# A change to a kernel

A Trainium2 kernel in raw Bass. Each change is traced through the code before it is run; then its result is given, and at the end why.

## The inputs

The reference program's inputs, by name, type and shape:

~~~text
x: float32 [128, 64, 128]
ctx_1024: float32 [128, 64, 128]
mask_BxSxS2_ik1: int32 [128, 64, 64]
L0_attn_Wq: float32 [128, 128]
L0_attn_Wk: float32 [128, 128]
L0_attn_Wv: float32 [128, 128]
L0_attn_Wo: float32 [128, 128]
L0_attn_norm_const: float32 [1, 16, 1, 1]
L0_xattn_Wq: float32 [128, 128]
L0_xattn_bq: float32 [128]
L0_xattn_Wk: float32 [128, 128]
L0_xattn_bk: float32 [128]
L0_xattn_Wv: float32 [128, 128]
L0_xattn_bv: float32 [128]
L0_xattn_Wo: float32 [128, 128]
L0_xattn_bo: float32 [128]
L0_ffn_w1: float32 [512, 128]
L0_ffn_conv_w: float32 [512, 1, 3]
L0_ffn_conv_b: float32 [512]
L0_ffn_w2: float32 [128, 512]
L1_attn_W_qkv: float32 [128, 384]
L1_attn_b_qkv: float32 [384]
L1_attn_A_qkv: float32 [128, 8]
L1_attn_B_qkv: float32 [8, 384]
L1_attn_W_proj: float32 [128, 128]
L1_attn_b_proj: float32 [128]
L1_attn_A_proj: float32 [128, 8]
L1_attn_B_proj: float32 [8, 128]
L1_xattn_Wq: float32 [16, 128, 8]
L1_xattn_Wk: float32 [16, 128, 8]
L1_xattn_Wv: float32 [16, 128, 8]
L1_xattn_Wu: float32 [128, 128]
L1_xattn_bu: float32 [128]
L1_ffn_router_w: float32 [128, 8]
L1_ffn_router_b: float32 [8]
L1_ffn_w1: float32 [8, 128, 1024]
L1_ffn_w2: float32 [8, 512, 128]
~~~

## The kernel

This version passes the check below. Parts that the changes do not touch are left out, as marked.

~~~python
from contextlib import ExitStack
from dataclasses import dataclass
import numpy as np
import concourse.bass as bass
from concourse import mybir
F32 = mybir.dt.float32
BF16 = mybir.dt.bfloat16
I32 = mybir.dt.int32
ALU = mybir.AluOpType
ACT = mybir.ActivationFunctionType
AX = mybir.AxisListType
P = 128
D = 128
S = 64
# ... lines 15 to 22 stand in the diff
F = 512
FC = F // P
X_FIRST = 8
CONV_BANK = 3
BSTEP = 32
BROWS = 2 * BSTEP + 1
E = 8
# ... lines 30 to 33 left out
C_ID, C_BLK, C_TRI, C_ONES, C_QM, C_KM, C_VM, C_IOTA = 0, 128, 256, 384, 512, 514, 522, 524
# ... lines 35 to 43 left out
GROUP = 8
XRING = 8
WRING = 4
TOTALS = 13
NO_TOKEN = 2.0 ** 20
def constants():
    c = np.zeros((P, C_N), np.float32)
    p = np.arange(P)
    c[:, C_ID:C_ID + P] = np.eye(P)
    c[:, C_BLK:C_BLK + P] = (p[:, None] // HD) == (p[None, :] // HD)
# ... lines 54 to 60 stand in the diff
    return c
class Core:
    def __init__(self, nc, nt):
        self.nc, self.nt, self.held = nc, nt, []
    def sem(self, name):
        self.held.append(self.nc.alloc_semaphore(name=name))
        return self.held[-1]
# ... lines 68 to 72 left out
def wait(eng, sem, value):
    if isinstance(value, int) and value <= 0:
        return
    eng.wait_ge(sem, value)
def pipeline(eng, nt, lead, body, unroll=1):
# ... lines 78 to 85 left out
def pipeline_pairs(eng, nt, lead, body, unroll=4):
# ... lines 87 to 94 left out
def pipeline_ring(eng, nt, lead, body, ring=RING):
# ... lines 96 to 103 left out
def pipeline_groups(eng, nt, lead, first, trail, body, group=GROUP):
# ... lines 105 to 114 left out
class Raw:
    def __init__(self, nc, ctx):
        def sb(name, shape, dt=F32):
            return ctx.enter_context(nc.sbuf_tensor(name, shape, dt))
# ... lines 119 to 173 left out
def prepare_linear(nc, k, a):
    with ExitStack() as ctx:
        def sb(name, shape, dt=F32):
            return ctx.enter_context(nc.sbuf_tensor(name, shape, dt))
# ... lines 178 to 218 left out
def prepare(nc, k, a):
    with ExitStack() as ctx:
        def sb(name, shape, dt=F32):
            return ctx.enter_context(nc.sbuf_tensor(name, shape, dt))
# ... lines 223 to 236 left out
        with nc.Block() as block:
# ... lines 238 to 251 left out
            def _(pe):
                pe.wait_ge(raw.loaded, raw.count)
                ident = k.const[:, C_ID:C_ID + P]
# ... lines 255 to 261 left out
                nc.tensor.matmul(pst[:, 6, 0:2], k.const[:, C_ONES:C_ONES + P], asum[:, :], start=True, stop=True).then_inc(s["total"], 1)
# ... lines 263 to 282 left out
            def _(dve):
                step = [0]
                order = k.sem("prep_dve_order")
# ... lines 286 to 337 left out
def layernorm_scale(nc, dve, k, n, ln, out, r=None, ready=None):
# ... lines 339 to 348 left out
def linear_attention(nc, k, a):
    with ExitStack() as ctx:
        def sb(name, shape, dt=F32):
            return ctx.enter_context(nc.sbuf_tensor("lin_" + name, shape, dt))
        def ps(name, w=512):
            return ctx.enter_context(nc.psum_tensor("lin_ps_" + name, [P, w], F32))
        ln = layernorm_memory(nc, k, ctx, "lin")
        xn = [sb(f"xn{i}", [P, D]) for i in range(2)]
# ... lines 357 to 363 left out
        at = sb("at", [P, P])
        ps_qkv = [ps("qkv0"), ps("qkv1")]
        ps_xt, ps_kv, ps_qt, ps_at, ps_y = (ps(n) for n in ("xt", "kv", "qt", "at", "y"))
# ... lines 367 to 369 left out
        nt = k.nt
        ident = k.const[:, C_ID:C_ID + P]
        def live(n):
            return not isinstance(n, int) or 0 <= n < nt
        with nc.Block() as block:
# ... lines 375 to 378 left out
            def _(dve):
# ... lines 380 to 387 left out
                def body(t, q):
# ... lines 389 to 412 left out
                    if live(t):
                        dve.wait_ge(s["y_done"], t + 1)
                        xs = k.x[:, col(t), :].rearrange("p a d -> p (a d)")
                        nc.vector.tensor_tensor(xs, xs, ps_y[:, 0:D], ALU.add).then_inc(s["x_done"], 1)
# ... lines 417 to 470 left out
            def _(pe):
                def body(t, q):
# ... lines 473 to 476 left out
                    if live(t + 2):
# ... lines 478 to 483 left out
                        nc.tensor.transpose(ps_qt[:, 0:P], qk[q][:, 0:D], ident).then_inc(s["kv_done"], 1)
                    if live(t + 4):
                        pe.wait_ge(s["xt_sb"], t + 5)
                        wait(pe, s["v_sb"], 2 * t + 6)
                        nc.tensor.matmul(ps_qkv[q][:, 0:3 * D], xt[q][:, :], k.w_lin[:, :], start=True, stop=True).then_inc(s["qkv_done"], 1)
                    if live(t):
                        pe.wait_ge(s["at_sb"], t + 1)
                        wait(pe, s["x_done"], t)
                        nc.tensor.matmul(ps_y[:, 0:D], at[:, :], k.w_lin_o[:, :], start=True, stop=True).then_inc(s["y_done"], 1)
# ... lines 493 to 516 left out
def softmax_attention(nc, k, tag, segs, after, between):
    with ExitStack() as ctx:
        def sb(name, shape, dt=F32):
            return ctx.enter_context(nc.sbuf_tensor(f"{tag}_{name}", shape, dt))
        def ps(name, w=512):
            return ctx.enter_context(nc.psum_tensor(f"{tag}_ps_{name}", [P, w], F32))
        ln = layernorm_memory(nc, k, ctx, tag)
        nt = k.nt
        last_seg = segs[-1]
        off = nt * (len(segs) - 1)
        total = nt * len(segs)
        cross, masked, route = last_seg.ctx_in is not None, last_seg.mask_in is not None, last_seg.route
        ctx_in, mask_in = last_seg.ctx_in, last_seg.mask_in
        xn = sb("xn", [P, D])
# ... lines 531 to 541 stand in the diff
        pt = sb("pt", [P, 1024])
        mx = sb("mx", [P, 16])
        ri = sb("ri", [P, NPAIR, 2])
        on = sb("on", [P, NPAIR, 2, HD])
        ot = sb("ot", [P, P])
        if masked:
            mi = sb("mi", [P, 2, S], I32)
            mb = sb("mb", [P, 2, S], BF16)
            twice = sb("twice", [P, 2, S], BF16)
        if route:
            xn2 = sb("route_xn", [P, D])
# ... lines 553 to 556 left out
            lg, lgb, eq, df, ex, cand, iota8, r1 = (sb("route_" + n, [P, GROUP, E]) for n in (
                "lg", "lgb", "eq", "df", "ex", "cand", "iota", "r1"))
            hotb = sb("route_hot", [P, GROUP, E], BF16)
            hs = sb("route_hot_sum", [P, E], BF16)
            trib = sb("route_tri", [P, 2, P], BF16)
            mx8, idx8, sm8, gate8, posf = (sb("route_" + n, [P, GROUP]) for n in ("mx", "idx", "sm", "gate", "posf"))
            rk = sb("route_rank", [P, GROUP * E + E])
            base, base0, cnt, ends, onee = (sb("route_" + n, [P, E]) for n in ("base", "base0", "cnt", "ends", "one"))
# ... lines 565 to 573 stand in the diff
                 "rstats", "rmv", "rve", "rpow", "rprod", "rshift", "rtail", "rxn", "rt_done", "l_done", "lg_sb", "order",
                 "ex_out", "ranks", "rk_sb", "scattered", "totals"] * route + ["ctx_in"] * cross + ["mask_in", "mb"] * masked
# ... lines 576 to 582 stand in the diff
            return t // nt if seg is None else seg
        def at(t, seg):
            return segs[number(t, seg)]
        def tile_of(t, seg):
            return t - nt * (min(max(t // nt, 0), len(segs) - 1) if seg is None else seg)
        def routed(t, seg):
            return route and (0 <= t - off < nt if seg is None else seg == len(segs) - 1)
        def grouped(t, seg):
            return route and (t - off >= GROUP + 2 if seg is None else seg == len(segs) - 1)
        def run(eng, body, middle, trail=GROUP - 1):
# ... lines 593 to 609 left out
            with eng.Fori(0, turns) as turn:
                for u in range(RING):
                    middle(turn * RING + (1 + u), (1 + u) % RING)
            for t in range(1 + RING * turns, nt - 6):
                middle(t, t % RING)
            for i in range(6):
                middle(nt - 6 + i, (nt - 6 + i) % RING)
                some(nt - 6 + i, nt - 5 + i, (nt, total))
            some(nt, nt + 3, (nt, total))
# ... lines 619 to 625 stand in the diff
                    if not isinstance(t, int) or 0 <= t + 5 < nt:
                        if not isinstance(t, int) or t + 5 > 0:
                            wait(sp, s["t_done"], t + before + 5)
                        elif before:
                            sp.wait_ge(s["t_done"], first)
                        sp.dma_start(cn[:, :], ctx_in[col(t + 5), :, :].rearrange("a p d -> p (a d)")).then_inc(s["ctx_in"], 16)
                    if masked and (not isinstance(t, int) or 0 <= t + 4 < nt):
                        wait(sp, s["mb"], t + 4)
# ... lines 634 to 640 left out
            def _(dve):
# ... lines 642 to 656 left out
                if masked:
                    for h2 in range(2):
                        rows = slice(S * h2, S * h2 + S)
                        nc.vector.tensor_copy(twice[rows, :, :], k.const[rows, C_ID + S * h2:C_ID + S * h2 + S].unsqueeze(1)
                                              .broadcast_to([S, 2, S]))
                if route:
# ... lines 663 to 667 left out
                    nc.vector.tensor_scalar(base0[:, :], k.const[:, C_IOTA:C_IOTA + E], float(REGION), None, ALU.mult)
                    nc.vector.tensor_scalar(base[:, :], k.const[:, C_IOTA:C_IOTA + E], float(REGION), None,
                                            ALU.mult).then_inc(s["consts"], 1)
                    dve.wait_ge(s["consts"], 3)
                mid.constants()
                def over(ap):
                    return ap.unsqueeze(2).broadcast_to([P, GROUP, E])
                def body(t, r, g, seg, span):
                    def live(x):
# ... lines 677 to 693 stand in the diff
                        o = ps_o[:, 0:NPAIR * 2 * VW].rearrange("p (g b c) -> p g b c", g=NPAIR, b=2)
                        nc.vector.reciprocal(ri[:, :, :], o[:, :, :, VW - 1]).then_inc(s["ri_done"], 1)
                    if live(t + 6):
                        if isinstance(t, int) and t in (nt - 6, nt + 1) and span[0] == nt:
                            dve.wait_ge(mid.s["x_done"], min(t, nt))
                        if isinstance(t, int) and t in (off - 6, off + 1):
                            dve.wait_ge(s["x_done"], t)
# ... lines 701 to 705 left out
                    if routed(t - 1, seg):
                        dve.wait_ge(s["rstats"], n)
                        wait(dve, s["rxn"], n - 2)
                    if live(t):
                        dve.wait_ge(s["ri_done"], t + 1)
                        wait(dve, s["ot_done"], t)
                        for h2 in range(2):
                            for b in range(2):
                                rows = slice(S * h2, S * h2 + S)
# ... lines 715 to 720 left out
                    if routed(t - 1, seg):
                        nc.vector.bn_aggr(mv2[(r + 1) % 2][:, :], rst[:, :]).then_inc(s["rmv"], 1)
                    if live(t + 3):
                        largest(0)
                        largest(1)
                        subtract(0)
                        subtract(1)
                    if live(t):
# ... lines 729 to 740 stand in the diff
                    if grouped(t, seg):
                        def after(n):
                            dve.wait_ge(s["order"], 16 * (g - 1) + n)
                        if r == 3:
                            dve.wait_ge(s["lg_sb"], g)
                            nc.vector.tensor_tensor(lgb[:, :, :], lg[:, :, :], k.router_b[:, :].unsqueeze(1).broadcast_to([P, GROUP, E]),
                                                    ALU.add).then_inc(s["order"], 1)
                            after(1)
                            nc.vector.tensor_reduce(mx8[:, :], lgb[:, :, :], axis=AX.X, op=ALU.max).then_inc(s["order"], 1)
                            after(2)
                            nc.vector.tensor_tensor(eq[:, :, :], lgb[:, :, :], over(mx8[:, :]), ALU.is_equal).then_inc(s["order"], 1)
                            nc.vector.tensor_tensor(df[:, :, :], lgb[:, :, :], over(mx8[:, :]), ALU.subtract).then_inc(s["order"], 1)
                        if r == 4:
                            after(4)
                            nc.vector.scalar_tensor_tensor(
                                cand[:, :, :].rearrange("p a e -> p (a e)"), eq[:, :, :].rearrange("p a e -> p (a e)"), -float(E),
                                iota8[:, :, :].rearrange("p a e -> p (a e)"), ALU.mult, ALU.add).then_inc(s["order"], 1)
                            after(5)
                            nc.vector.tensor_reduce(idx8[:, :], cand[:, :, :], axis=AX.X, op=ALU.min).then_inc(s["order"], 1)
                            after(6)
                            nc.vector.tensor_tensor(hotb[:, :, :], cand[:, :, :], over(idx8[:, :]), ALU.is_equal).then_inc(s["order"], 1)
                            after(7)
                            with nc.allow_low_precision("counts up to 8 are exact"):
                                nc.vector.tensor_reduce(hs[:, :], hotb[:, :, :].rearrange("p t e -> p e t"), axis=AX.X,
                                                        op=ALU.add).then_inc(s["order"], 1)
                        if r == 5:
                            dve.wait_ge(s["ex_out"], g)
                            nc.vector.tensor_reduce(sm8[:, :], ex[:, :, :], axis=AX.X, op=ALU.add).then_inc(s["order"], 1)
                            after(9)
                            nc.vector.reciprocal(gate8[:, :], sm8[:, :]).then_inc(s["order"], 1)
                        if r == 6:
                            dve.wait_ge(s["rk_sb"], g)
                            nc.vector.tensor_tensor(r1[:, :, :], rk[:, 0:GROUP * E].rearrange("p (t e) -> p t e", e=E),
                                                    base[:, :].unsqueeze(1).broadcast_to([P, GROUP, E]), ALU.add).then_inc(s["order"], 1)
                            after(11)
                            nc.vector.tensor_tensor(r1[:, :, :], r1[:, :, :], hotb[:, :, :], ALU.mult).then_inc(s["order"], 1)
                            nc.vector.tensor_tensor(base[:, :], base[:, :], rk[:, GROUP * E:], ALU.add).then_inc(s["order"], 1)
                            after(13)
                            nc.vector.tensor_reduce(posf[:, :], r1[:, :, :], axis=AX.X, op=ALU.add).then_inc(s["order"], 1)
                            after(14)
                            nc.vector.tensor_copy(k.xr[:, col(8 * (g - 1), GROUP), GATE], gate8[:, :]).then_inc(s["order"], 1)
                            nc.vector.tensor_copy(k.place[:, col(8 * (g - 1), GROUP)], posf[:, :]).then_inc(s["order"], 1)
                run(dve, body, mid.engines["dve"](dve))
                dve.wait_ge(s["x_done"], total)
# ... lines 785 to 808 left out
            def _(pool):
                pool.wait_ge(s["consts"], 3 if route else 2)
                pool.wait_ge(mid.s["consts"], 1)
                if route:
                    pool.wait_ge(k.zeroed, 16)
                def body(t, r, g, seg, span):
                    def live(x):
                        return not isinstance(x, int) or span[0] <= x < span[1]
                    n = t - off
                    if routed(t - 15, seg):
                        m = n - 15
                        pool.wait_ge(s["order"], 16 * (m // GROUP) + 16)
# ... lines 821 to 824 left out
                    if live(t + 6):
                        layernorm_rstd(nc, pool, t + 6, ln)
                        pool.wait_ge(ln["rstd"], t + 7)
                        nc.gpsimd.tensor_tensor(minus[:, 1:2], ln["mv"][:, 0:1], ln["r"][:, :], ALU.mult).then_inc(s["product"], 1)
                        pool.wait_ge(s["product"], t + 7)
                        nc.gpsimd.tensor_tensor(shift[:, :], minus[:, 0:1], minus[:, 1:2], ALU.mult).then_inc(s["shift"], 1)
                    if routed(t - 1, seg):
                        mv, sh = mv2[(r + 1) % 2], shift2[(r + 1) % 2]
                        pool.wait_ge(s["rmv"], n)
                        nc.gpsimd.tensor_tensor(ve2[:, :], mv[:, 1:2], ln["eps"][:, :], ALU.add).then_inc(s["rve"], 1)
                        pool.wait_ge(s["rve"], n)
                        nc.gpsimd.tensor_tensor(mv[:, 1:2], ve2[:, :], ln["half"][:, :], ALU.pow).then_inc(s["rpow"], 1)
                        pool.wait_ge(s["rpow"], n)
                        nc.gpsimd.tensor_tensor(pr2[:, :], mv[:, 0:1], mv[:, 1:2], ALU.mult).then_inc(s["rprod"], 1)
                        nc.gpsimd.tensor_copy(k.xr[:, n - 1, MEAN:RSTD + 1], mv[:, :]).then_inc(s["rtail"], 1)
                        pool.wait_ge(s["rprod"], n)
# ... lines 841 to 851 stand in the diff
                        xs = k.x[:, col(tile_of(t + 4, seg)), :].rearrange("p a d -> p (a d)")
                        nc.gpsimd.tensor_tensor(xs, xs, at(t + 4, seg).bo, ALU.add).then_inc(s["biased"], 1)
                run(pool, body, mid.engines["pool"](pool), 2 * GROUP - 1)
                if route:
                    pool.wait_ge(s["scattered"], 16 * nt)
            @block.scalar
            def _(act):
                act.wait_ge(s["consts"], 3 if route else 2)
                act.wait_ge(mid.s["consts"], 1)
                def body(t, r, g, seg, span):
                    def live(x):
                        return not isinstance(x, int) or span[0] <= x < span[1]
                    n = t - off
                    def exponentials(hf):
# ... lines 866 to 881 stand in the diff
                        k_in = ps_j[:, P:2 * P].rearrange("p (b q) -> p b q", b=2)
                        bias_k = at(t + 4, seg).bias_k
                        if bias_k is None:
# ... lines 885 to 891 stand in the diff
                                                 scale=qmask[:, h2:h2 + 1]).then_inc(s["q_sb"], 1)
                        for b in range(2):
                            rows = slice(S * b, S * b + S)
                            wait(act, s["av_done"], t + 1)
# ... lines 896 to 923 stand in the diff
                    if live(t + 6):
                        act.wait_ge(s["shift"], t + 7)
                        wait(act, s["t_done"], t + 6)
                        nc.scalar.activation(xn[:, :], k.x[:, col(tile_of(t + 6, seg)), :].rearrange("p a d -> p (a d)"), ACT.Identity,
                                             bias=shift[:, 0:1], scale=ln["r"][:, 0:1]).then_inc(ln["normed"], 1)
                    if routed(t - 1, seg):
                        q = (r + 1) % 2
                        nc.scalar.activation(xn2[:, :], k.x[:, col(n - 1), :].rearrange("p a d -> p (a d)"), ACT.Identity,
                                             bias=shift2[q][:, 0:1], scale=mv2[q][:, 1:2]).then_inc(s["rxn"], 1)
                run(act, body, mid.engines["act"](act))
            @block.tensor
            def _(pe):
                pe.wait_ge(s["consts"], 3 if route else 2)
                pe.wait_ge(mid.s["consts"], 1)
                if route:
                    pe.wait_ge(k.expert_weights, 48)
                def body(t, r, g, seg, span):
                    def live(x):
                        return not isinstance(x, int) or span[0] <= x < span[1]
# ... lines 943 to 963 stand in the diff
                        pe.wait_ge(s["q_sb"], 2 * t + 8)
                        wait(pe, s["sub_done"], 2 * t + 6)
# ... lines 966 to 1005 stand in the diff
                        wait(pe, s["v_sb"], 2 * t + 8)
                        nc.tensor.matmul(ps_j[:, P:2 * P], w[:, 1, :], xct[:, kv:kv + P], start=True, stop=True)
# ... lines 1008 to 1054 stand in the diff
    ln = layernorm_memory(nc, k, ctx, "ffn")
    nt = k.nt
    xr, xq, xd = (sb(n, [P, D]) for n in ("xr", "xq", "xd"))
    xn = [sb(f"xn{i}", [P, D]) for i in range(2)]
    shift = sb("ln_shift", [P, 1])
    minus = sb("ln_minus", [P, 2])
    xdt = [sb(f"xdt{i}", [P, 3, 2, S]) for i in range(RING)]
# ... lines 1062 to 1070 left out
    ps_xt, ps_h, ps_y = banks[0], banks[1:3], banks[4]
# ... lines 1072 to 1075 left out
    ident = k.const[:, C_ID:C_ID + P]
    def live(n):
        return not isinstance(n, int) or 0 <= n < nt
# ... lines 1079 to 1086 left out
    def on_dve(dve):
        def body(t, r):
            if isinstance(t, int) and t == -7:
                dve.wait_ge(left["x_done"], nt - 6)
            if isinstance(t, int) and t == 0:
                dve.wait_ge(left["x_done"], nt)
# ... lines 1093 to 1109 left out
            if live(t):
                dve.wait_ge(s["y_done"], t + 1)
                dve.wait_ge(s["r2"], t + 1)
                xs = k.x[:, col(t), :].rearrange("p a d -> p (a d)")
                nc.vector.scalar_tensor_tensor(xs, ps_y[:, 0:D], r2[:, col(t)], xs, ALU.mult, ALU.add).then_inc(s["x_done"], 1)
# ... lines 1115 to 1134 left out
    def on_pool(pool):
        def body(t, r):
            if live(t + 7):
                layernorm_rstd(nc, pool, t + 7, ln)
                pool.wait_ge(ln["rstd"], t + 8)
                nc.gpsimd.tensor_tensor(minus[:, 1:2], ln["mv"][:, 0:1], ln["r"][:, :], ALU.mult).then_inc(s["product"], 1)
                pool.wait_ge(s["product"], t + 8)
                nc.gpsimd.tensor_tensor(shift[:, :], minus[:, 0:1], minus[:, 1:2], ALU.mult).then_inc(s["shift"], 1)
            if live(t + 2):
                pool.wait_ge(s["step1"], t + 3)
                nc.gpsimd.tensor_tensor(r2[:, col(t + 2)], step[1][:, :], k.wscale[:, 1:2], ALU.mult).then_inc(s["r2"], 1)
        return body
    def on_act(act):
        def body(t, r):
            if live(t + 1):
                act.wait_ge(s["gqt_done"], t + 2)
                wait(act, s["y_done"], t + 1)
                nc.scalar.activation(gqt[:, :], ps_gq, ACT.Copy).then_inc(s["gqt_sb"], 1)
# ... lines 1153 to 1157 left out
            if live(t + 7):
                act.wait_ge(s["shift"], t + 8)
                wait(act, s["xr"], t + 6)
                nc.scalar.activation(xn[(r + 1) % 2][:, :], k.x[:, col(t + 7), :].rearrange("p a d -> p (a d)"), ACT.Identity,
                                     bias=shift[:, 0:1], scale=ln["r"][:, 0:1]).then_inc(ln["normed"], 1)
# ... lines 1163 to 1166 left out
            if live(t + 6):
                act.wait_ge(s["xq"], t + 7)
                wait(act, s["xt_done"], t + 6)
                nc.scalar.activation(xd[:, :], xq[:, :], ACT.Copy, scale=step[0][:, 0:1]).then_inc(s["xd"], 1)
            if live(t + 5):
                act.wait_ge(s["xt_done"], t + 6)
                wait(act, s["h_done"], t + 2)
                tokens = ps_xt[:, 0:P].rearrange("p (b q) -> p b q", b=2)
                nc.scalar.activation(xdt[(r + 1) % RING][:, 1, :, :], tokens, ACT.Copy)
                nc.scalar.activation(xdt[(r + 1) % RING][:, 0, :, 1:S], tokens[:, :, 0:S - 1], ACT.Copy)
                nc.scalar.activation(xdt[(r + 1) % RING][:, 2, :, 0:S - 1], tokens[:, :, 1:S], ACT.Copy).then_inc(s["xt_sb"], 1)
        return body
# ... lines 1179 to 1190 stand in the diff
            if isinstance(t, int) and t == 0:
                pe.wait_ge(left["x_done"], nt)
            if live(t):
                pe.wait_ge(s["gqt_sb"], t + 1)
                wait(pe, s["x_done"], t)
                for c in range(FC):
                    last = nc.tensor.matmul(ps_y[:, 0:D], gqt[:, c * P:(c + 1) * P], k.w2t[:, c, :],
                                            start=c == 0, stop=c == FC - 1)
                last.then_inc(s["y_done"], 1)
# ... lines 1200 to 1214 left out
            if live(t + 5):
                pe.wait_ge(s["xd"], t + 6)
                wait(pe, s["xt_sb"], t + 5)
                nc.tensor.transpose(ps_xt[:, 0:P], xd[:, :], ident).then_inc(s["xt_done"], 1)
        return body
    return Between(constants, {"dve": on_dve, "pool": on_pool, "act": on_act, "pe": on_pe}, s)
def experts(nc, k, ctx, block, scattered, totals, banks, out, w1):
    nt = k.nt
    ne = nt + E - 1
    def sb(name, shape, dt=F32):
        return ctx.enter_context(nc.sbuf_tensor("exp_" + name, shape, dt))
    xg = [sb(f"xg{i}", [P, R]) for i in range(XRING)]
    w1b = [sb(f"w1b{i}", [P, 2 * F]) for i in range(WRING)]
    xn = sb("xn", [P, D])
# ... lines 1229 to 1234 left out
    ps_g, ps_u, ps_y, ps_t = banks[0:2], banks[2:4], banks[4:6], banks[6]
# ... lines 1236 to 1240 left out
    def live(n):
        return not isinstance(n, int) or 0 <= n < ne
    @block.sync
    def _(sp):
        sp.wait_ge(totals, TOTALS)
        def weights(t, r, free=0):
            e = sp.value_load(k.owner[0:1, col(t)], min_val=0, max_val=E - 1)
            wait(sp, s["up_done"], free)
            sp.dma_start(w1b[r % WRING][:, :], w1[bass.ds(e, 1), :, :].rearrange("one d f -> d (one f)")
                         ).then_inc(s[f"w_in{r % WRING}"], 16)
# ... lines 1251 to 1326 left out
                nc.tensor.transpose(ps_t[:, 0:P], xn[:, :], k.const[:, C_ID:C_ID + P]).then_inc(s["t_done"], 1)
# ... lines 1328 to 1350 left out
def decoder(nc, a, out):
    nt = a["x"].shape[0] // 2
    with ExitStack() as ctx:
        def sb(name, shape, dt=F32):
            return ctx.enter_context(nc.sbuf_tensor(name, shape, dt))
# ... lines 1356 to 1358 left out
        k.const = sb("const_sb", [P, C_N])
# ... lines 1360 to 1373 left out
        k.router_w = sb("router_w", [P, E])
# ... lines 1375 to 1422 left out
~~~

## The check

Each version is built for the chip and then run in the instruction-level simulator with its race detector on. The run must end, and the outputs must be finite and agree with the reference within bounds. A version can fail by a data race, a semaphore race, a deadlock, NaN or inf, wrong values, a read of memory that it has not written, or a refusal by the build. The simulator fills memory that was never written with NaN and refuses most reads of bytes that still belong to an earlier tile.

## Change 1, to the kernel above

~~~diff
--- before.py
+++ after.py
@@ -15,8 +15,8 @@
 H = 16
 HD = D // H
 NPAIR = H // 2
-NPH = NPAIR // 2
-HALF = P // 2
+QUARTER = P // 4
+NPQ = NPAIR // 4
 RING = 4
 VW = 2 * HD + 1
 VPAD = 96 - 2 * VW
@@ -54,7 +54,7 @@
     c[:, C_TRI:C_TRI + P] = p[:, None] < p[None, :]
     c[:, C_ONES:C_ONES + P] = 1.0
     c[:, C_QM:C_QM + 2] = (p[:, None] // HD % 2 == np.arange(2)[None, :]) * (1.0 / np.sqrt(np.float32(HD)))
-    c[:, C_KM:C_KM + NPH] = p[:, None] // (2 * HD) % NPH == np.arange(NPH)[None, :]
+    c[:, C_KM:C_KM + NPQ] = p[:, None] // (2 * HD) % NPQ == np.arange(NPQ)[None, :]
     c[:, C_VM:C_VM + 2] = (p[:, None] // S) == np.arange(2)[None, :]
     c[:, C_IOTA:C_IOTA + N_IOTA] = np.arange(N_IOTA)[None, :]
     c[:, C_TOKEN:C_TOKEN + N_TILES] = np.arange(N_TILES)[None, :] * P + p[:, None]
@@ -531,11 +531,11 @@
         shift = sb("ln_shift", [P, 1])
         minus = sb("ln_minus", [P, 2])
         cn = sb("cn", [P, D]) if cross else None
-        xct = sb("xct", [P, 3 * P])
+        xcts = [sb(f"xct{i}", [P, 3 * P]) for i in range(2)]
         qm = sb("qm", [P, 2, 2, S])
         qb = sb("qb", [P, len(segs), 2])
         kt = sb("kt", [P, 2, S])
-        km = sb("km", [P, 2, NPH, S])
+        km = sb("km", [P, 2, NPQ, S])
         vb = [sb(f"vb{i}", [P, NPAIR * 2 * VW + VPAD]) for i in range(RING)]
         vbv = [v[:, 0:NPAIR * 2 * VW].rearrange("p (g b c) -> p g b c", g=NPAIR, b=2) for v in vb]
         pr = [sb(f"pr{i}", [P, 1024]) for i in range(2)]
@@ -565,9 +565,14 @@
             ne = k.nt + E - 1
             ge = sb("route_ge", [1, ne, E])
             own = sb("route_own", [1, 2, ne])
-        ps_s = ctx.enter_context(nc.psum_tensor(f"{tag}_ps_s", [P, 2, 512], F32))
-        ps_pt = [ps("pt0"), ps("pt1")]
-        ps_m, ps_j, ps_o, ps_y = ps("m"), ps("j"), ps("o"), ps("y")
+        ps_s = ctx.enter_context(nc.psum_tensor(f"{tag}_ps_s", [P, 4, 512], F32))
+        ps_pt, ps_m, ps_j, ps_o = ps("pt"), ps("m"), ps("j"), ps("o")
+        ps_y = ps_m[:, 3 * P:4 * P]
+        o_w = NPAIR * 2 * VW
+        ps_ot = ps_o[:, o_w:o_w + P]
+        ps_l = ps_o[:, o_w + P:o_w + P + GROUP * E]
+        rank_w = GROUP * E
+        ps_r = ps_j[:, 3 * P:3 * P + rank_w + E]
         names = ["consts", "product", "shift", "t_done", "xct_sb", "ot_done", "ot_sb", "proj_done", "q_sb", "k_sb", "km_done", "v_sb",
                  "s_done", "max_done", "sub_done", "exp_done", "pt_done", "pt_sb", "av_done", "ri_done", "on_done", "y_done",
                  "biased", "x_done"] + [
@@ -576,7 +581,7 @@
         s = {n: k.sem(f"{tag}_{n}") for n in names}
         ident = k.const[:, C_ID:C_ID + P]
         qmask = k.const[:, C_QM:C_QM + 2]
-        kmask = k.const[:, C_KM:C_KM + NPH]
+        kmask = k.const[:, C_KM:C_KM + NPQ]
         vmask = k.const[:, C_VM:C_VM + 2]
         av_w = 2 * VW + VPAD
         def number(t, seg):
@@ -619,7 +624,7 @@
             loop(nt + 3, 2 * nt - 6, 1)
             some(2 * nt - 6, total + trail, (nt, total))
         with nc.Block() as block:
-            mid = between(nc, k, ctx, block, [ps_m[:, :], ps_j[:, :], ps_s[:, 0, :], ps_pt[1][:, :], ps_y[:, :]], s)
+            mid = between(nc, k, ctx, block, [ps_j[:, :], ps_s[:, 1, :], ps_s[:, 0, :], ps_pt[:, :], ps_o[:, :]], s)
             @block.sync
             def _(sp):
                 def body(t, before, first, masked):
@@ -677,17 +682,17 @@
                         return not isinstance(x, int) or span[0] <= x < span[1]
                     n = t - off
                     def scores_of(hf):
-                        return ps_s[:, hf, :].rearrange("p (c x) -> p c x", x=S)
+                        return ps_s[:, 2 * hf:2 * hf + 2, 0:256].rearrange("p j (c x) -> p j c x", x=S)
                     def largest(hf):
-                        dve.wait_ge(s["s_done"], 2 * t + 7 + hf)
-                        nc.vector.tensor_reduce(mx[:, 8 * hf:8 * hf + 8], scores_of(hf), axis=AX.X,
+                        dve.wait_ge(s["s_done"], 4 * t + 14 + 2 * hf)
+                        nc.vector.tensor_reduce(mx[:, 8 * hf:8 * hf + 8].rearrange("p (j c) -> p j c", j=2), scores_of(hf), axis=AX.X,
                                                 op=ALU.max).then_inc(s["max_done"], 1)
                     def subtract(hf):
                         dve.wait_ge(s["max_done"], 2 * t + 7 + hf)
                         wait(dve, s["pt_done"], 2 * t + 3 + hf)
                         nc.vector.tensor_tensor(
-                            pr[(r + 3) % 2][:, 512 * hf:512 * hf + 512].rearrange("p (c x) -> p c x", x=S), scores_of(hf),
-                            mx[:, 8 * hf:8 * hf + 8].unsqueeze(2).broadcast_to([P, 8, S]),
+                            pr[(r + 3) % 2][:, 512 * hf:512 * hf + 512].rearrange("p (j c x) -> p j c x", j=2, x=S), scores_of(hf),
+                            mx[:, 8 * hf:8 * hf + 8].rearrange("p (j c) -> p j c", j=2).unsqueeze(3).broadcast_to([P, 2, 4, S]),
                             ALU.subtract).then_inc(s["sub_done"], 1)
                     if live(t):
                         dve.wait_ge(s["av_done"], t + 1)
@@ -729,12 +734,12 @@
                         dve.wait_ge(s["biased"], t + 1)
                         dve.wait_ge(s["y_done"], t + 1)
                         xs = k.x[:, col(tile_of(t, seg)), :].rearrange("p a d -> p (a d)")
-                        nc.vector.tensor_tensor(xs, xs, ps_y[:, 0:D], ALU.add).then_inc(s["x_done"], 1)
+                        nc.vector.tensor_tensor(xs, xs, ps_y, ALU.add).then_inc(s["x_done"], 1)
                     if routed(t, seg):
                         dve.wait_ge(s["x_done"], t + 1)
                     if masked and live(t + 4) and at(t + 4, seg).mask_in is not None:
                         dve.wait_ge(s["mask_in"], 32 * (n + 5))
-                        wait(dve, s["s_done"], 2 * t + 8)
+                        wait(dve, s["s_done"], 4 * t + 16)
                         nc.vector.tensor_scalar(mb[:, :, :], mi[:, :, :], 0.0, MASKED, ALU.is_equal, ALU.mult).then_inc(s["mb"], 1)
                     if routed(t, seg):
                         nc.vector.bn_stats(rst[:, :], k.x[:, col(n), :].rearrange("p a d -> p (a d)")).then_inc(s["rstats"], 1)
@@ -841,11 +846,11 @@
                         nc.gpsimd.tensor_tensor(sh[:, :], minus[:, 0:1], pr2[:, :], ALU.mult).then_inc(s["rshift"], 1)
                     if live(t + 4):
                         pool.wait_ge(s["k_sb"], t + 5)
-                        wait(pool, s["s_done"], 2 * t + 8)
+                        wait(pool, s["s_done"], 4 * t + 16)
                         for b in range(2):
                             last = nc.gpsimd.tensor_tensor(
-                                km[:, b, :, :], kt[:, b, :].unsqueeze(1).broadcast_to([P, NPH, S]),
-                                kmask.unsqueeze(2).broadcast_to([P, NPH, S]), ALU.mult)
+                                km[:, b, :, :], kt[:, b, :].unsqueeze(1).broadcast_to([P, NPQ, S]),
+                                kmask.unsqueeze(2).broadcast_to([P, NPQ, S]), ALU.mult)
                         last.then_inc(s["km_done"], 1)
                     if live(t + 4):
                         pool.wait_ge(ln["normed"], t + 5)
@@ -866,16 +871,28 @@
                         act.wait_ge(s["sub_done"], 2 * t + 7 + hf)
                         c = pr[(r + 3) % 2][:, 512 * hf:512 * hf + 512]
                         nc.scalar.activation(c, c, ACT.Exp).then_inc(s["exp_done"], 1)
+                    def weights(hf):
+                        act.wait_ge(s["pt_done"], 2 * t + 3 + hf)
+                        wait(act, s["av_done"], t + 1)
+                        nc.scalar.activation(pt[:, 512 * hf:512 * hf + 512], ps_pt[:, :], ACT.Copy).then_inc(s["pt_sb"], 1)
                     if live(t + 1):
-                        for hf in range(2):
-                            act.wait_ge(s["pt_done"], 2 * t + 3 + hf)
-                            wait(act, s["av_done"], t + 1)
-                            nc.scalar.activation(pt[:, 512 * hf:512 * hf + 512], ps_pt[hf][:, :],
-                                                 ACT.Copy).then_inc(s["pt_sb"], 1)
+                        weights(0)
+                    lo = 0 if live(t + 5) else 2 * P
+                    hi = 3 * P if routed(t - 2, seg) else 2 * P if live(t + 5) and at(t + 5, seg).ctx_in is not None else P
+                    if live(t + 5):
+                        act.wait_ge(s["t_done"], t + 6)
+                    if routed(t - 2, seg):
+                        act.wait_ge(s["rt_done"], n - 1)
+                    if hi > lo:
+                        nc.scalar.activation(xcts[(r + 1) % 2][:, lo:hi], ps_m[:, lo:hi], ACT.Copy).then_inc(s["xct_sb"], 1)
                     if live(t):
                         act.wait_ge(s["ot_done"], t + 1)
                         wait(act, s["y_done"], t)
-                        nc.scalar.activation(ot[:, :], ps_y[:, P:2 * P], ACT.Copy).then_inc(s["ot_sb"], 1)
+                        nc.scalar.activation(ot[:, :], ps_ot, ACT.Copy).then_inc(s["ot_sb"], 1)
+                    if grouped(t, seg) and r == 3:
+                        act.wait_ge(s["l_done"], 8 * g)
+                        wait(act, s["order"], 16 * (g - 2) + 1)
+                        nc.scalar.activation(lg[:, :, :].rearrange("p t e -> p (t e)"), ps_l, ACT.Copy).then_inc(s["lg_sb"], 1)
                     if live(t + 4):
                         act.wait_ge(s["proj_done"], t + 5)
                         wait(act, s["km_done"], t + 4)
@@ -885,7 +902,10 @@
                             nc.scalar.activation(kt[:, :, :], k_in, ACT.Copy).then_inc(s["k_sb"], 1)
                         else:
                             nc.scalar.activation(kt[:, :, :], k_in, ACT.Identity, bias=bias_k).then_inc(s["k_sb"], 1)
-                        wait(act, s["s_done"], 2 * t + 8)
+                    if live(t + 1):
+                        weights(1)
+                    if live(t + 4):
+                        wait(act, s["s_done"], 4 * t + 16)
                         q_in = ps_j[:, 0:P].rearrange("p (b q) -> p b q", b=2)
                         for h2 in range(2):
                             nc.scalar.activation(qm[:, :, h2, :], q_in, ACT.Identity, bias=qb[:, number(t + 4, seg), h2:h2 + 1],
@@ -896,28 +916,15 @@
                             nc.scalar.activation(vbv[r % RING][rows, :, b, 0:2 * HD],
                                                  ps_j[rows, 2 * P:3 * P].rearrange("p (g c) -> p g c", g=NPAIR),
                                                  ACT.Copy).then_inc(s["v_sb"], 1)
-                    if grouped(t, seg) and r == 2:
-                        act.wait_ge(s["l_done"], 8 * g)
-                        wait(act, s["order"], 16 * (g - 2) + 1)
-                        nc.scalar.activation(lg[:, :, :].rearrange("p t e -> p (t e)"), ps_j[:, 3 * P:3 * P + GROUP * E],
-                                             ACT.Copy).then_inc(s["lg_sb"], 1)
+                    if grouped(t, seg) and r == 5:
+                        act.wait_ge(s["ranks"], g)
+                        nc.scalar.activation(rk[:, :], ps_r, ACT.Copy).then_inc(s["rk_sb"], 1)
                     if live(t + 3):
                         exponentials(0)
                         exponentials(1)
                     if grouped(t, seg) and r == 4:
                         act.wait_ge(s["order"], 16 * (g - 1) + 4)
                         nc.scalar.activation(ex[:, :, :], df[:, :, :], ACT.Exp).then_inc(s["ex_out"], 1)
-                    lo = 0 if live(t + 5) else 2 * P
-                    hi = 3 * P if routed(t - 2, seg) else 2 * P if live(t + 5) and at(t + 5, seg).ctx_in is not None else P
-                    if live(t + 5):
-                        act.wait_ge(s["t_done"], t + 6)
-                    if routed(t - 2, seg):
-                        act.wait_ge(s["rt_done"], n - 1)
-                    if hi > lo:
-                        nc.scalar.activation(xct[:, lo:hi], ps_m[:, lo:hi], ACT.Copy).then_inc(s["xct_sb"], 1)
-                    if grouped(t, seg) and r == 5:
-                        act.wait_ge(s["ranks"], g)
-                        nc.scalar.activation(rk[:, :], ps_m[:, 3 * P:3 * P + GROUP * E + E], ACT.Copy).then_inc(s["rk_sb"], 1)
                     if routed(t - 1, seg):
                         act.wait_ge(s["rshift"], n)
                         wait(act, s["rt_done"], n - 1)
@@ -943,21 +950,18 @@
                     n = t - off
                     def weights_t(hf):
                         pe.wait_ge(s["exp_done"], 2 * t + 3 + hf)
-                        wait(pe, s["pt_sb"], 2 * t + 1 + hf)
+                        wait(pe, s["pt_sb"], 2 * t + 2 + hf)
                         for i in range(4):
                             c = 512 * hf + P * i
-                            last = nc.tensor.transpose(ps_pt[hf][:, P * i:P * i + P], pr[(r + 1) % 2][:, c:c + P], ident)
+                            last = nc.tensor.transpose(ps_pt[:, P * i:P * i + P], pr[(r + 1) % 2][:, c:c + P], ident)
                         last.then_inc(s["pt_done"], 1)
                     if isinstance(t, int) and span[0] == nt:
-                        if t == nt - 5:
+                        if t == nt - 4:
                             pe.wait_ge(mid.s["xt_sb"], nt)
-                        if t == nt - 4:
-                            pe.wait_ge(mid.s["g"], nt - 1)
                         if t == nt - 3:
                             pe.wait_ge(mid.s["g"], nt)
                         if t == nt - 1:
                             pe.wait_ge(mid.s["gqt_sb"], nt)
-                        if t == nt:
                             pe.wait_ge(mid.s["x_done"], nt)
                     if live(t + 3):
                         pe.wait_ge(s["km_done"], t + 4)
@@ -966,40 +970,57 @@
                         mask = at(t + 3, seg).mask_in is not None
                         if mask:
                             pe.wait_ge(s["mb"], n + 4)
-                            for hf in range(2):
-                                rows = slice(HALF * hf, HALF * hf + HALF)
-                                nc.tensor.matmul(ps_s[:, hf, :].rearrange("p (g c) -> p g c", g=4),
+                            for j in (0, 2, 1, 3):
+                                rows = slice(S * (j // 2), S * (j // 2) + S)
+                                nc.tensor.matmul(ps_s[:, j, 0:256].rearrange("p (g c) -> p g c", g=NPQ),
                                                  twice[rows, :, :].rearrange("p h c -> p (h c)"),
-                                                 mb[rows, :, :].rearrange("p b c -> p (b c)").unsqueeze(1).broadcast_to([S, 4, P]),
+                                                 mb[rows, :, :].rearrange("p b c -> p (b c)").unsqueeze(1).broadcast_to([S, NPQ, P]),
                                                  start=True, stop=False)
                         for b in range(2):
-                            for hf in range(2):
-                                rows = slice(HALF * hf, HALF * hf + HALF)
+                            for j in range(4):
+                                rows = slice(QUARTER * j, QUARTER * j + QUARTER)
                                 last = nc.tensor.matmul(
-                                    ps_s[:, hf, :].rearrange("p (g b c) -> p g b c", g=4, b=2)[:, :, b, :],
+                                    ps_s[:, j, 0:256].rearrange("p (g b c) -> p g b c", g=NPQ, b=2)[:, :, b, :],
                                     qm[rows, b, :, :].rearrange("p h c -> p (h c)"), km[rows, b, :, :],
                                     start=not mask, stop=not mask or b == 1)
                                 if b == 1:
                                     last.then_inc(s["s_done"], 1)
                     if live(t + 1):
                         weights_t(0)
-                        weights_t(1)
+                    if live(t + 5):
+                        pe.wait_ge(ln["normed"], t + 6)
+                        wait(pe, s["xct_sb"], t + 5)
+                        wait(pe, s["x_done"], t)
+                        last = nc.tensor.transpose(ps_m[:, 0:P], xn[:, :], ident)
+                        if at(t + 5, seg).ctx_in is not None:
+                            pe.wait_ge(s["ctx_in"], 16 * (t + 6 - (nt if isinstance(t, int) and t + 5 >= off else 0)))
+                            last = nc.tensor.transpose(ps_m[:, P:2 * P], cn[:, :], ident)
+                        last.then_inc(s["t_done"], 1)
+                    if routed(t - 2, seg):
+                        pe.wait_ge(s["rxn"], n - 1)
+                        wait(pe, s["xct_sb"], t + 5)
+                        wait(pe, s["x_done"], min(t, total))
+                        nc.tensor.transpose(ps_m[:, 2 * P:3 * P], xn2[:, :], ident).then_inc(s["rt_done"], 1)
                     if live(t):
                         pe.wait_ge(s["on_done"], t + 1)
-                        wait(pe, s["x_done"], t)
-                        nc.tensor.transpose(ps_y[:, P:2 * P], on[:, :, :, :].rearrange("p g h d -> p (g h d)"),
+                        nc.tensor.transpose(ps_ot, on[:, :, :, :].rearrange("p g h d -> p (g h d)"),
                                             ident).then_inc(s["ot_done"], 1)
-                    if routed(t - 3, seg):
-                        pe.wait_ge(s["xct_sb"], t + 5)
-                        wait(pe, s["v_sb"], 2 * min(t + 4, total) if isinstance(t, int) else 2 * t + 8)
-                        if r == 3:
-                            wait(pe, s["lg_sb"], g - 1 if isinstance(t, int) and n < 2 * GROUP else g)
-                        slot = 3 * P + E * ((r + 5) % GROUP)
-                        nc.tensor.matmul(ps_j[:, slot:slot + E], xct[:, 2 * P:3 * P], k.router_w[:, :], start=True,
-                                         stop=True).then_inc(s["l_done"], 1)
+                    if grouped(t, seg) and r == 5:
+                        pe.wait_ge(s["order"], 16 * (g - 1) + 8)
+                        wait(pe, s["v_sb"], 2 * min(t + 4, total))
+                        nc.tensor.matmul(ps_r[:, 0:rank_w], trib[:, 0, :], hotb[:, :, :].rearrange("p t e -> p (t e)"),
+                                         start=True, stop=False)
+                        for d in range(1, GROUP):
+                            nc.tensor.matmul(ps_r[:, d * E:rank_w], trib[:, 1, :],
+                                             hotb[:, 0:GROUP - d, :].rearrange("p t e -> p (t e)"), start=False, stop=d == GROUP - 1)
+                        nc.tensor.matmul(ps_r[:, rank_w:rank_w + E], trib[:, 1, :], hs[:, :], start=True,
+                                         stop=True).then_inc(s["ranks"], 1)
+                    if r == 6 and grouped(t, seg):
+                        wait(pe, s["rk_sb"], g)
                     if live(t + 4):
                         w = at(t + 4, seg).w
                         kv = P if at(t + 4, seg).ctx_in is not None else 0
+                        xct = xcts[r % 2]
                         pe.wait_ge(s["xct_sb"], t + 5)
                         wait(pe, s["k_sb"], t + 4)
                         wait(pe, s["q_sb"], 2 * t + 8)
@@ -1008,47 +1029,34 @@
                         nc.tensor.matmul(ps_j[:, 0:P], w[:, 0, :], xct[:, 0:P], start=True, stop=True)
                         nc.tensor.matmul(ps_j[:, 2 * P:3 * P], xct[:, kv:kv + P], w[:, 2, :], start=True,
                                          stop=True).then_inc(s["proj_done"], 1)
-                    if grouped(t, seg) and r == 5:
-                        pe.wait_ge(s["order"], 16 * (g - 1) + 8)
-                        wait(pe, s["xct_sb"], min(t + 5, total + 7) if isinstance(t, int) else t + 5)
-                        width = GROUP * E
-                        nc.tensor.matmul(ps_m[:, 3 * P:3 * P + width], trib[:, 0, :], hotb[:, :, :].rearrange("p t e -> p (t e)"),
-                                         start=True, stop=False)
-                        for d in range(1, GROUP):
-                            nc.tensor.matmul(ps_m[:, 3 * P + d * E:3 * P + width], trib[:, 1, :],
-                                             hotb[:, 0:GROUP - d, :].rearrange("p t e -> p (t e)"), start=False, stop=d == GROUP - 1)
-                        nc.tensor.matmul(ps_m[:, 3 * P + width:3 * P + width + E], trib[:, 1, :], hs[:, :], start=True,
-                                         stop=True).then_inc(s["ranks"], 1)
-                    if r == 6 and grouped(t, seg):
-                        wait(pe, s["rk_sb"], g)
-                    if live(t + 5):
-                        pe.wait_ge(ln["normed"], t + 6)
-                        wait(pe, s["xct_sb"], t + 5)
-                        last = nc.tensor.transpose(ps_m[:, 0:P], xn[:, :], ident)
-                        if at(t + 5, seg).ctx_in is not None:
-                            pe.wait_ge(s["ctx_in"], 16 * (t + 6 - (nt if isinstance(t, int) and t + 5 >= off else 0)))
-                            last = nc.tensor.transpose(ps_m[:, P:2 * P], cn[:, :], ident)
-                        last.then_inc(s["t_done"], 1)
-                    if routed(t - 2, seg):
-                        pe.wait_ge(s["rxn"], n - 1)
-                        wait(pe, s["xct_sb"], t + 5)
-                        nc.tensor.transpose(ps_m[:, 2 * P:3 * P], xn2[:, :], ident).then_inc(s["rt_done"], 1)
+                    if live(t + 1):
+                        weights_t(1)
                     if live(t):
                         pe.wait_ge(s["ot_sb"], t + 1)
-                        wait(pe, s["x_done"], t)
-                        nc.tensor.matmul(ps_y[:, 0:D], ot[:, :], at(t, seg).w[:, 3, :], start=True, stop=True).then_inc(s["y_done"], 1)
+                        if live(t + 5) or routed(t - 2, seg):
+                            pe.wait_ge(s["xct_sb"], t + 6)
+                        nc.tensor.matmul(ps_y, ot[:, :], at(t, seg).w[:, 3, :], start=True, stop=True).then_inc(s["y_done"], 1)
+                    if routed(t - 3, seg):
+                        pe.wait_ge(s["xct_sb"], t + 5)
+                        if r == 3 and grouped(t, seg):
+                            wait(pe, s["lg_sb"], g)
+                        slot = E * ((r + 5) % GROUP)
+                        nc.tensor.matmul(ps_l[:, slot:slot + E], xcts[r % 2][:, 2 * P:3 * P], k.router_w[:, :], start=True,
+                                         stop=True).then_inc(s["l_done"], 1)
                     if live(t + 1):
-                        pe.wait_ge(s["pt_sb"], 2 * t + 4)
                         pe.wait_ge(s["v_sb"], 2 * t + 4)
                         wait(pe, s["on_done"], t + 1)
-                        for g in range(NPAIR):
-                            last = nc.tensor.matmul(ps_o[:, 2 * VW * g:2 * VW * g + av_w], pt[:, P * g:P * g + P],
-                                                    vb[(r + 1) % RING][:, 2 * VW * g:2 * VW * g + av_w], start=True, stop=True)
+                        for i in range(NPAIR):
+                            if i % 4 == 0:
+                                pe.wait_ge(s["pt_sb"], 2 * t + 3 + i // 4)
+                            width = av_w if i + 1 < NPAIR else 2 * VW
+                            last = nc.tensor.matmul(ps_o[:, 2 * VW * i:2 * VW * i + width], pt[:, P * i:P * i + P],
+                                                    vb[(r + 1) % RING][:, 2 * VW * i:2 * VW * i + width], start=True, stop=True)
                         last.then_inc(s["av_done"], 1)
                 run(pe, body, mid.engines["pe"](pe))
             if after is not None:
                 after(nc, k, ctx, block, s["scattered"], s["totals"],
-                      [ps_s[:, 0, :], ps_s[:, 1, :], ps_pt[0][:, :], ps_pt[1][:, :], ps_o[:, :], ps_y[:, :], ps_j[:, :]])
+                      [ps_s[:, 0, :], ps_s[:, 1, :], ps_s[:, 2, :], ps_s[:, 3, :], ps_pt[:, :], ps_o[:, :], ps_j[:, :]])
 def bit_ffn(nc, k, ctx, block, banks, left):
     def sb(name, shape, dt=F32):
         return ctx.enter_context(nc.sbuf_tensor("ffn_" + name, shape, dt))
@@ -1179,12 +1187,10 @@
     def on_pe(pe):
         def body(t, r):
             if isinstance(t, int) and t == -5:
-                pe.wait_ge(left["xct_sb"], nt)
-            if isinstance(t, int) and t == -3:
                 pe.wait_ge(left["k_sb"], nt)
                 pe.wait_ge(left["q_sb"], 2 * nt)
                 pe.wait_ge(left["v_sb"], 2 * nt)
-            if isinstance(t, int) and t == -2:
+            if isinstance(t, int) and t == -3:
                 pe.wait_ge(left["sub_done"], 2 * nt)
             if isinstance(t, int) and t == -1:
                 pe.wait_ge(left["pt_sb"], 2 * nt)
~~~

### Trace

1. Hunks in order.
   - Constants: `NPH`/`HALF` become `NPQ`=2 and `QUARTER`=32; the `C_KM` mask narrows from 4 to 2 columns.
   - Buffers: `xct` becomes `xcts[2]`; `km` becomes [P,2,2,64].
   - PSUM: `ps_s` takes four banks, `ps_pt` one; `ps_y` moves into `ps_m`, `ps_ot` and `ps_l` into `ps_o`, `ps_r` into `ps_j`.
   - The FFN between the segments gets banks j, s1, s0, pt, o.
   - DVE: maximum and subtraction over two banks per half; `s_done` counts four per tile.
   - Pool: `km` with the new counts.
   - ACT: `weights(0)`, the `xcts` copy, `ot`, `lg` at r=3, k, `weights(1)`, q, v, `rk`.
   - PE: transitions, score quarters, one `ps_pt`, earlier transposes and ranks, later logits, new AV widths.
   - Expert banks and FFN entry waits.

2. Heads. HD=8, so a pair covers 16 partitions and a quarter covers two pairs. `p // 16 % 2` selects the pair inside its quarter. Quarter j writes [P,2,64] for each b into `ps_s[:, j, 0:256]`; 2·2·64=256. Starts 0, 32, 64, 96 are row positions that the Trainium skill's TensorE page allows, and each quarter has its own bank. The mask's K=64 tiles cover rows 0–63 (banks 0, 1) and 64–127 (banks 2, 3), so each later 32-row accumulation shares rows with the mask matmul of its bank. The mask starts all 256 columns, b=0 adds with stop false, and b=1 closes. The pair order over j, g matches the eight slots of `mx` that each half uses.

3. Score counts. Tile t+3 ends at 4(t+3)+4=4t+16, and its first two quarters at 4t+14. For t=-3 these are 4 and 2. `largest(0)` reads banks 0, 1 after two completions, `largest(1)` after four. TensorE matmuls complete in order by the skill. Pool, q and mask overwrites wait for 4t+16, the end of the previous use. The DVE view has three free dimensions, [2,4,64], matching `pr` and the broadcast maxima.

4. PSUM space: 4+1+1+1+1=8 banks. In `ps_o`, o_w=8·34=272, `ps_ot` is 272–400 and `ps_l` is 400–464. `ps_r` ends at 384+72=456. Does AV overwrite `ps_ot`? For i=6 it covers 204–300, so 28 columns are hit; i=7 ends at 272. In body t, PE waits `ot_sb >= t+1` before y, and AV of t+1 comes later; body t+1 then transposes all 128 columns afresh. The clobbered columns are dead.

5. Bank `ps_o` between engines. DVE's reads end with `on_done` t+1, which PE awaits before the ot transpose. ACT reads after `ot_done`. At n=8g+3 ACT also copies `ps_l` after `l_done >= 8g`, the logit issued at n=8g+2. PE at r=3 waits `lg_sb` g before its next logit, and AV follows that. First case: g=1, n=11, count 8. Last group: n=nt+3 has neither a logit nor a live AV. No collision remains.

6. Bank `ps_m`. The copy in body t makes `xct_sb` t+6; y waits for it while a copy exists. DVE then adds `ps_y` and raises `x_done` t+1. Body t+1's transposes wait for that count. At t=total-1 the routed copy gives total+5, the awaited number. DVE's add, ACT's copy and PE's writes alternate.

7. `xcts` parity. Body t writes index (r+1)%2, and body t+1 reads r'%2, the same buffer. ACT reuses a buffer only after body t+1's `t_done` or `rt_done`, behind body t's projections and logits on PE. The final logit at t=total+2 waits total+7, supplied by the copy at total+1.

8. One `ps_pt`. PE half 0 waits `pt_sb` 2t+2, half 1 waits 2t+3. ACT does `weights(0)`, then k after `proj_done`, then `weights(1)`; PE projects before half 1. For t=0: 2, 3, then AV at 3 and 4. No cycle.

9. Ranks at r=5 wait for `v_sb` 2(t+4), which ends ACT's reads of `ps_j`. ACT reads `ps_r` after the t+4 v copies, hence after the projections. At r=6 PE waits `rk_sb` before projecting again. The accumulating matmuls are not interrupted.

10. Transitions. FFN's `ps_xt` is now j and waits at -5 for k, q, v. Both `ps_h` banks lie in `ps_s`, waited at -3 through `sub_done`. `ps_pt` waits at -1 and `ps_o` at 0. Back again: projection at nt-4 waits `xt_sb`, scores at nt-3 wait `g`, weights and AV at nt-1 wait `gqt_sb` and `x_done`; `middle(nt-1)` precedes that body. The FFN's h and gate lines are left out, so their exact leads cannot be checked.

11. A remaining question: `min(t + 4, total)` and `min(t, total)` no longer have the `isinstance(t, int)` guard. If t is a loop expression, Python must decide a comparison while building. Inside the loop the mathematical value is t+4 or t, as the removed alternative gave. The group loop's lines and the expression's comparison are not printed; a refusal or an overlarge wait is possible but not established.

12. Expert banks are distinct and come after the last main bodies on each queue; `ps_m` is not handed over.

13. Forecast: the riskiest new access is AV spilling into `ps_ot`, closed by `pe.wait_ge(s["ot_sb"], t + 1)` and the full later transpose. The printed orders and counts hold; the unguarded `min` is the main uncertainty. A pass is the likelier result.

Verdict before the run: it passes the check (chance of passing: 60 in 100).

### Result

The version passed the check. It also gave the right result on a Trainium2 chip.

## Why change 1 passed

A near version failed with a data race:

~~~text
PsumBankConflict: PSUM bank conflict (core 0): PE WRITE(sx_ps_m) and the earlier DVE READ(sx_ps_m) both use PSUM bank 5, partitions 0-31, and nothing orders them: the earlier instruction is DVE instruction #1286 and engine PE is only synchronized with DVE instructions through #1281.
Prior Instruction I-2101 : DVE TensorTensor wait:S[sx_y_done]>=61 out=[dt.float32@x_sb_set+7920:[[8448, 128], [1, 128]]] in=[dt.float32@x_sb_set+7920:[[8448, 128], [1, 128]], dt.float32@sx_ps_m_set+384:[[512, 128], [1, 128]]] op=AluOpType.add  update:S[sx_x_done]++1
[cut]
~~~

From that version to this one:

~~~diff
--- before.py
+++ after.py
@@ -625,5 +625,5 @@
             some(2 * nt - 6, total + trail, (nt, total))
         with nc.Block() as block:
-            mid = between(nc, k, ctx, block, [ps_m[:, :], ps_j[:, :], ps_s[:, 0, :], ps_pt[:, :], ps_o[:, :]], s)
+            mid = between(nc, k, ctx, block, [ps_j[:, :], ps_s[:, 1, :], ps_s[:, 0, :], ps_pt[:, :], ps_o[:, :]], s)
             @block.sync
             def _(sp):
@@ -957,8 +957,6 @@
                         last.then_inc(s["pt_done"], 1)
                     if isinstance(t, int) and span[0] == nt:
-                        if t == nt - 5:
+                        if t == nt - 4:
                             pe.wait_ge(mid.s["xt_sb"], nt)
-                        if t == nt - 4:
-                            pe.wait_ge(mid.s["g"], nt - 1)
                         if t == nt - 3:
                             pe.wait_ge(mid.s["g"], nt)
@@ -1190,10 +1188,8 @@
         def body(t, r):
             if isinstance(t, int) and t == -5:
-                pe.wait_ge(left["xct_sb"], nt)
-            if isinstance(t, int) and t == -3:
                 pe.wait_ge(left["k_sb"], nt)
                 pe.wait_ge(left["q_sb"], 2 * nt)
                 pe.wait_ge(left["v_sb"], 2 * nt)
-            if isinstance(t, int) and t == -2:
+            if isinstance(t, int) and t == -3:
                 pe.wait_ge(left["sub_done"], 2 * nt)
             if isinstance(t, int) and t == -1:
~~~

The fragile place is the handover from attention to the FFN. The change puts `ps_y` in `ps_m`, so until the last tile DVE reads that bank in `nc.vector.tensor_tensor(xs, xs, ps_y, ALU.add)`. The FFN's first transposes, `live(t + 5)` from t = -5, run while those adds are still due.

The near version gave `ps_m` to the FFN as `ps_xt`, guarded at -5 by `pe.wait_ge(left["xct_sb"], nt)`. That count orders ACT's copies out of `ps_m`, not DVE's add. The message names exactly that add (`sx_y_done` >= 61, reading `sx_ps_m`) against a PE write; the write is likely the FFN transpose, since the message does not print it. Before the change `ps_y` was a bank of its own, so the same wait sufficed.

Here `ps_xt` is `ps_j`. Its last attention readers are ACT's k, q and v copies, all awaited at -5. `ps_h` moves to two `ps_s` banks, guarded by `sub_done` at -3. On return, `mid.s["xt_sb"]` holds the first projection into `ps_j` at nt - 4.

The rule, that two engines on one PSUM bank and quadrant need an order, comes from the message and the Trainium skill's PSUM page.

The trace in hindsight. Step 10 decided it: it matched the new FFN banks to their waits, though it did not say why `ps_m` would fail, and step 13 ranked the AV spill higher.

Step 7 is one body off in "only after body t+1's `t_done`". A buffer written in body t is read in body t+1 and rewritten in body t+2, after body t+2's `t_done` or `rt_done`, behind body t+1's projections and logits.

Step 11 is false in "or t, as the removed alternative gave": the removed `rt_done` block had no `x_done` wait; `min(t, total)` is new.

The result settles step 11's doubt about the unguarded `min` and step 10's about the unseen FFN lines. Step 12's order of the experts rested on left-out lines.

To carry over. When a change moves a result into a PSUM bank that a later stage reuses, list every engine that still reads the bank and check that each one's last read is ordered before the later stage's first write, by the handover wait or an earlier one, not only another reader's.
